# A change to a kernel

A Trainium2 kernel in raw Bass. Each change is traced through the code before it is run; then its result is given, and at the end why.

## The inputs

From the reference program:

~~~python
kernel_name = 'mk_conv_preact_d2_conv_nchw256_r4_b4fd0d'
~~~

The reference program's inputs, by name, type and shape:

~~~text
x: float32 [8, 64, 24, 24]
L0_conv_w_off: float32 [128, 64, 3, 3]
L0_conv_gamma: float32 [64]
L0_conv_beta: float32 [64]
L0_conv_w_pw: float32 [64, 64]
L1_conv_w1: float32 [8, 64]
L1_conv_b1: float32 [8]
L1_conv_w2: float32 [64, 8]
L1_conv_b2: float32 [64]
~~~

## The kernel

This version passes the check below. Parts that the changes do not touch are left out, as marked.

~~~python
import concourse.bass as bass
from concourse import mybir
from contextlib import ExitStack
def deform_conv_then_covariance_attention(nc, x, w_off, gamma, beta, w_pw, w1, b1, w2, b2, out):
    f32 = mybir.dt.float32
    i32 = mybir.dt.int32
    u32 = mybir.dt.uint32
    ALU = mybir.AluOpType
    ACT = mybir.ActivationFunctionType
    AXX = mybir.AxisListType.X
    MAX = bass.bass_isa.ReduceOp.max
    P = 128
    B, C, H, W = x.shape
    HID = w1.shape[0]
    T = B // 2
    PIX = H * W
    HH = H // 2
    Q = HH * W
    GR = W + 4
    GN = GR * GR
    GW = GR * (GR + 1)
    MR, MC = HH + 2, W + 2
    NP = HH // 2
    BANK = 512
    TP = Q // 3
    UNITS = 3 * T
    MAGIC = 1.5 * 2.0 ** 23
    ITERS = 5
    EPS = 1e-5
    HALF_BITS = 0x3F000000
    STATS = 6
    EARLY = range(1, 3)
# ... lines 33 to 36 left out
    with ctx:
        def sb(name, shape, dt=f32):
            return ctx.enter_context(nc.sbuf_tensor(name, shape, dt))
        def sem(name):
            return ctx.enter_context(nc.semaphore(name))
# ... lines 42 to 60 left out
        blockones = sb("ones_per_image", [P, P])
        wst = sb("w_pw_stacked", [P, C])
        ones = sb("ones", [P, P])
        id64 = sb("ident_per_image", [P, C])
# ... lines 65 to 116 left out
        sums = sb("bn_sums", [P, 2, 2])
        mom = sb("bn_moments", [P, 2])
# ... lines 119 to 124 left out
        rsum = sb("relu_sums", [P, B])
        srn = sb("sum_rows", [B, C])
        sapart = sb("sum_rows_apart", [B, B, C])
        mc = sb("x1_mean", [P, T])
        dev2 = sb("mean_deviation_squared", [P, T])
        dprod = sb("diagonal_products", [P, T, C])
        dsum = sb("second_moments", [P, T])
        q3 = sb("gn2_moment", [P, T])
        v3 = sb("gn2_var", [P, T])
        sd3 = sb("gn2_std", [P, T])
        rhs3 = sb("rstd_diagonals_and_shares", [P, T * C + T])
        vals = sb("rstd_and_mean_offset", [P, 2, T])
        tr = sb("trace", [P, T])
        rtr = sb("one_over_trace", [P, T])
        snorm = sb("sqrt_norm", [P, T])
        S = sb("ns_s", [P, T, C])
        X = sb("ns_u_and_factor", [P, T, 1 + C])
        vv = sb("pooled", [P, 2, T])
        hd = sb("hidden", [HID, 2, T])
        att = sb("attention", [P, T])
        ar = sb("attention_rstd", [P, T])
        s1 = sb("out_scale", [P, T])
        c1 = sb("out_shift", [P, T])
        yo = sb("result", [P, B, Q])
        gmap_d = nc.dram_tensor("gmap_scratch", [B * C, GN], f32).ap()
        off_d = nc.dram_tensor("offset_scratch", [P * B * Q, 2], f32).ap()
        off_dv = off_d.rearrange("(p b q) k -> p b (q k)", p=P, b=B)
        ps = ctx.enter_context(nc.psum_tensor("ps", [P, 8, BANK], f32))
        pstat = ps[:, 4, :]
        NS_BANK = (2, 6, 7, 3)
        Q_DVE, Q_ACT = (0, 2), (1, 3)
        XT_BANK = (0, 1, 2, 3, 5, 6)
        XT_ACT = (1, 3, 5)
        NAT_BANK = (5, 0, 1)
        pcov = ps[:, 7, 0:T * C].rearrange("p (t c) -> p t c", c=C)
        prow = ps[:, 3, 0:T * C].rearrange("p (t c) -> p t c", c=C)
        ptrace = ps[:, 3, T * C:T * C + T]
        places = pstat[:, 224:224 + Q]
        x_in = [sem(f"x_tile_in_{t}") for t in range(T)]
        w_in = sem("w_off_in")
        small_in = sem("small_inputs_in")
        wpn_zero = sem("w_pw_zeroed")
        pool_steps = sem("pool_steps")
        dve_steps = sem("dve_steps")
        act_steps = sem("act_steps")
        consts = sem("constants_ready")
# ... lines 171 to 203 left out
        late_steps = sem("dve_late_steps")
# ... lines 205 to 213 left out
        sums_ok = sem("bn_sums_ready")
# ... lines 215 to 217 left out
        rows_ok = sem("gather_rows_ready")
        slot_map_in = sem("slot_map_in")
        slot_off_in = sem("slot_offset_in")
        place_const_ok = sem("first_slot_place_constants_ready")
        place_steps = sem("first_slot_place_steps")
        place_ok = sem("first_slot_place_ready")
        slot_rc_ok = sem("first_slot_row_col_ready")
        tents_ok = sem("first_slot_tents_ready")
        weights_ok = sem("first_slot_weights_ready")
        bn_mv = sem("bn_moments_ready")
        bn_ps = sem("bn_channel_in_psum")
        bn_v = sem("bn_var_ready")
        bn_sd = sem("bn_std_ready")
        bn_ok = sem("bn_scale_ready")
        halfs_ok = sem("sum_of_halves_ready")
        xc_ok = sem("x_centered")
        xr_ok = sem("relu_out_ready")
        wst_ok = sem("w_pw_stacked_ready")
        pw_ok = sem("x1_t_in_psum")
        xt_act = sem("x1_t_copied_by_act")
        xt_dve = sem("x1_t_copied_by_dve")
        rs_ok = sem("relu_sums_ready")
        sums_ps = sem("x1_sums_in_psum")
        apart_ok = sem("sum_rows_apart_ready")
        mc_ok = sem("x1_mean_ready")
        gm_ps = sem("group_mean_in_psum")
        dev_ok = sem("mean_deviation_ready")
        cov_ps = sem("cov_in_psum")
        gn2_q = sem("gn2_moment_ready")
        gn2_vps = sem("gn2_var_in_psum")
        gn2_sd = sem("gn2_std_ready")
        rhs3_ok = sem("rstd_diagonals_ready")
        row_ps = sem("rstd_rows_in_psum")
        rtr_ok = sem("traces_ready")
        nat_ps = sem("x1_in_psum")
        nat_ok = sem("x1_ready")
        sn_ok = sem("sqrt_norm_ready")
        first_s_ok = sem("ns_first_s_ready")
        t_ok = sem("ns_factor_ready")
        q_ps = sem("ns_factor_squared_in_psum")
        q_ok = [sem(f"ns_factor_squared_ready_{k}") for k in range(2)]
        s_ps = sem("ns_next_s_in_psum")
        s_ok = sem("ns_next_s_ready")
# ... lines 261 to 271 left out
        class Steps:
            def __init__(self, eng, s, base=0, carrier=None):
                self.eng, self.s, self.base, self.n, self.carrier = eng, s, base, 0, carrier
            def then(self, ins):
                self.n = self.n + 1
                ins.then_inc(self.s, 1)
            def wait(self):
                self.eng.wait_ge(self.s, self.base + self.n)
                if self.carrier is not None:
                    self.eng.sem_inc(self.carrier, 1)
            def link(self, ins):
                self.then(ins)
                self.wait()
        def interior(b, p0, r0, c0):
            return gmap[p0:p0 + C, b, 0:GN].rearrange("p (r k) -> p r k", k=GR)[:, r0:r0 + H, c0:c0 + W]
        def conv_window(image_map, first, pairs):
            win = image_map[:, first:first + 2 * GR * pairs].rearrange("p (m k) -> p m k", k=2 * GR)
            return win[:, :, 0:2 * (GR - 2)].rearrange("p m (a k) -> p m a k", a=2)[:, :, :, 0:W]
        def windows(ap, n, step):
            return bass.AP(ap.tensor, ap.offset, [list(ap.ap[0]), [step, n]] + [list(d) for d in ap.ap[1:]])
        def level(t):
            return ps[:, NS_BANK[t], 0:1 + C]
        def rows(ap):
            return ap.rearrange("p (r k) -> p r k", k=W)
        def rows3(ap):
            return ap.rearrange("p d (r k) -> p d r k", k=W)
        chans, place, in_seven, image_row, offset_row, code = (found[:, j:j + 1] for j in range(6))
        in_half, first_row, at_W, row_bias, column_bias = (slp[:, 0:1], slp[:, 1:2], slp[:, 2:3], place_const[:, 0:1],
                                                           place_const[:, 1:2])
        magic, minus_magic, minus_two = (place_const[:, j:j + 1] for j in range(2, 5))
        def x_unit(u, first, cols):
            at = 2 * P * (u % 2) + first
            return ps[0:TP, XT_BANK[u // 2], at:at + cols]
        def xt_group(g):
            return xt[:, 2 * g:2 * g + 2].rearrange("p u h c -> p (u h c)"), ps[0:TP, XT_BANK[g], 0:4 * P]
# ... lines 307 to 309 left out
        def _(sp):
# ... lines 311 to 314 left out
            def copy_half_map(b):
                for hh in range(2):
                    first = GR * (1 + HH * hh) + 1
                    sp.dma_start(hmap[C * hh:C * hh + C, b].rearrange("p r k -> p (r k)"),
                                 gmap[0:C, b, first:first + MR * GR]).then_inc(half_map_in[b], 16)
            def save_map(b):
                sp.dma_start(gmap_d[bass.ds(b * C, C), :], gmap[0:C, b, 0:GN]).then_inc(gmap_saved, 16)
            def save_offsets(b):
                sp.wait_ge(off_ok, b + 1)
                sp.dma_start(off_dv[:, b, :], off[:, b].rearrange("p q k -> p (q k)")).then_inc(off_saved, 16)
# ... lines 325 to 345 left out
        def _(pool):
            steps = Steps(pool, pool_steps)
            nc.gpsimd.memset(gmap[:, :, 0:2 * GR + 2], 0.0).then_inc(maps_zero, 1)
            nc.gpsimd.memset(gmap[:, :, (H + 1) * GR + 2:GW], 0.0).then_inc(maps_zero, 1)
            nc.gpsimd.memset(windows(gmap[:, :, 3 * GR - 2:3 * GR + 2], H - 1, GR), 0.0).then_inc(maps_zero, 1)
            whole = dict(allow_small_or_imprecise_dtypes=True)
            steps.link(nc.gpsimd.iota(iotaq[:], [[1, B * Q]], base=0, channel_multiplier=0, **whole))
# ... lines 353 to 366 left out
            for hh in range(2):
                half = slice(C * hh, C * hh + C)
                pool.dma_start(wpn[half, half], w_pw).then_inc(small_in, 16)
                pool.dma_start(w1n[:, hh, :], w1).then_inc(small_in, 16)
                pool.dma_start(w2n[half, :], w2).then_inc(small_in, 16)
                pool.dma_start(gb[half, 0:1], gamma.rearrange("(c k) -> c k", k=1)).then_inc(small_in, 16)
# ... lines 373 to 381 left out
            def gather_map():
                nc.gpsimd.indirect_dma_start(slm[:].rearrange("p r k -> p (r k)"), None, gmap_d,
                                             bass.IndirectOffsetOnAxis(gidx[:, 1:2], 0)).then_inc(slot_map_in, 16)
            def gather_offset():
                nc.gpsimd.indirect_dma_start(slo[:], None, off_d, bass.IndirectOffsetOnAxis(gidx[:, 0:1], 0)
                                             ).then_inc(slot_off_in, 16)
# ... lines 388 to 411 left out
        def _(act):
            for par in range(2):
                act.dma_start(wn[C * par:C * par + C, :], w_off_rows[par]).then_inc(w_in, 16)
            def gn1_std(g, t0, t1):
                act.wait_ge(gn1_v, g)
                nc.scalar.activation(v1[:, t0:t1], v1[:, t0:t1], ACT.Sqrt, bias=eps[:]).then_inc(gn1_sd, 1)
            def normalised(b):
                t, src = b // 2, slice(C * (b % 2), C * (b % 2) + C)
                full = xp_[src, t, :].rearrange("p (r k) -> p r k", k=W)
                return full, dict(func=ACT.Identity, bias=nb1[src, t:t + 1], scale=r1[src, t:t + 1])
            def fill_gmap(b):
                if b == 0:
                    act.wait_ge(maps_zero, 3)
                full, gn = normalised(b)
                nc.scalar.activation(interior(b, 0, 2, 2), full, **gn).then_inc(gm_ok, 1)
            def left_differences(b, par):
                act.wait_ge(dx_ok, b + 1)
                if b >= 2:
                    act.wait_ge(image_done, b)
                nc.scalar.copy(rows3(hrow[:, par]), windows(dx[:, par, 0:HH, 0:W], 3, MC - 1)).then_inc(left_ok, 1)
                if b >= 2:
                    act.wait_ge(along, 4 * (b - 2) + 4)
                nc.scalar.copy(rows(mrow[:, par]), hmap[:, b, 0:HH, 1:1 + W]).then_inc(above_ok, 1)
            def positive_parts(b, par):
                act.wait_ge(conv_ok, b + 1)
                if b >= 2:
                    act.wait_ge(chosen, 2 * (b - 2) + 2)
                kq = ps[:, 2 * par:2 * par + 2, 0:Q].rearrange("p a (m k) -> p k a m", k=2)
                nc.scalar.activation(pos[:, par].rearrange("p k (a m) -> p k a m", a=2), kq,
                                     ACT.Relu).then_inc(pos_ok, 1)
            def save_offsets(b, par):
                flat = off[:, b].rearrange("p q k -> p (q k)")
                nc.scalar.copy(flat.rearrange("p (k n) -> p k n", k=2),
                               ps[:, 2 * par:2 * par + 2, 0:Q]).then_inc(off_ok, 1)
            def abs_parts(b, par):
                act.wait_ge(off_ok, b + 1)
                if b >= 2:
                    act.wait_ge(across, 2 * (b - 2) + 2)
                nc.scalar.activation(ab[:, par], off[:, b].rearrange("p q k -> p k q"), ACT.Abs).then_inc(abs_ok, 1)
            def far_mask(b):
                act.wait_ge(far_ok, b + 1)
                nc.scalar.activation(mask[:, b], far[:, b], ACT.Relu, bias=neg1[:],
                                     accum_out=excess[:, b:b + 1]).then_inc(mask_ok, 1)
            gn1_std(1, 0, 1)
            act.wait_ge(wtrans, 1)
            nc.scalar.copy(wt[:, 0:2, :].rearrange("p a n -> p (a n)"), ps[:, 5, 0:2 * P]).then_inc(pairs_ok, 1)
            act.wait_ge(gn1_ok, 1)
            fill_gmap(0)
            fill_gmap(1)
            act.wait_ge(wtrans, 2)
            nc.scalar.copy(wt[:, 3:6, :].rearrange("p a n -> p (a n)"), ps[:, 6, 0:3 * P]).then_inc(singles_ok, 1)
            for b in range(B):
                if b == 0:
# ... lines 465 to 488 left out
            nc.scalar.copy(w1t[:], ps[:, 7, P:P + HID])
            nc.scalar.copy(w2t[:], ps[0:HID, 7, 2 * P:3 * P]).then_inc(wready, 1)
            nc.scalar.activation(xmean[:], mv1[:, :, 0], ACT.Identity, scale=-1.0).then_inc(act_steps, 1)
            act.wait_ge(act_steps, 1)
            def center_x(t):
                nc.scalar.activation(xp_[:, t], xp_[:, t], ACT.Identity, bias=xmean[:, t:t + 1]).then_inc(xc_ok, 1)
            for t in range(2):
                center_x(t)
            act.wait_ge(places_ps, 1)
            act.wait_ge(rows_ok, 1)
            nc.scalar.activation(xr[:, 0], places, ACT.Sign, accum_out=counts[:, 1:2])
            nc.scalar.activation(xr[:, 1], mask[:, B - 1], ACT.Sign, accum_out=counts[:, 2:3]).then_inc(counts_ok, 1)
            act.wait_ge(place_const_ok, 5)
            slot_steps = Steps(act, place_steps)
# ... lines 503 to 506 left out
            nc.scalar.activation(slrc[:, 1:2], slrc[:, 0:1], ACT.Identity, bias=at_W,
                                 scale=-float(W)).then_inc(place_ok, 1)
            act.wait_ge(counts_ps, 1)
            nc.scalar.activation(mostrow[:], ps[0:1, 7, 0:P], ACT.Relu, bias=minus_two[0:1],
                                 accum_out=most[:]).then_inc(most_ok, 1)
            def sum_of_squares(g, b0, b1):
                act.wait_ge(zeroed, g + 1)
                nc.scalar.activation(x1[:, b0:b1], xd[:, b0:b1], ACT.Square,
                                     accum_out=sums[:, g, 1:2]).then_inc(sums_ok, 1)
            sum_of_squares(0, 0, STATS)
            center_x(2)
            act.wait_ge(positions_ok, 1)
            act.wait_ge(slot_rc_ok, 1)
            for k in range(2):
                last = nc.scalar.activation(stent[:, k], iotag[:], ACT.Abs, bias=slrc[:, k:k + 1], scale=-1.0)
            last.then_inc(act_steps, 1)
            act.wait_ge(act_steps, 2)
            nc.scalar.activation(stent[:], stent[:], ACT.Relu, bias=1.0, scale=-1.0).then_inc(tents_ok, 1)
            center_x(3)
            sum_of_squares(1, STATS, B)
            act.wait_ge(bn_v, 1)
            nc.scalar.activation(bnv[:, 0:1], bnv[:, 0:1], ACT.Sqrt, bias=eps[:], scale=-1.0).then_inc(bn_sd, 1)
            act.wait_ge(bn_ok, 1)
            for n, (b0, b1) in enumerate(((0, 1), (1, 2), (2, 4), (4, 6), (6, 8))):
                act.wait_ge(slot_put, n + 1)
                nc.scalar.activation(xr[:, b0:b1, :], xd[:, b0:b1, :], ACT.Relu, bias=bnv[:, 3:4],
                                     scale=bnv[:, 1:2]).then_inc(xr_ok, 1)
            for g in XT_ACT:
                act.wait_ge(pw_ok, g + 1)
                nc.scalar.copy(*xt_group(g)).then_inc(xt_act, 1)
            def copy_natural(j):
                act.wait_ge(nat_ps, j + 1)
                nc.scalar.activation(x1[:, j], ps[:, NAT_BANK[j % 3], 0:Q], ACT.Identity,
                                     bias=mv1[:, j // 2, 0:1]).then_inc(nat_ok, 1)
            for j in range(2):
                copy_natural(j)
            act.wait_ge(gn2_vps, 1)
            nc.scalar.activation(sd3[:], pstat[:, 48:48 + T], ACT.Sqrt, bias=eps[:], scale=0.5).then_inc(gn2_sd, 1)
            for j in range(2, 4):
                copy_natural(j)
            act.wait_ge(rtr_ok, 1)
            nc.scalar.activation(snorm[:], tr[:], ACT.Sqrt, scale=1.0 / PIX).then_inc(sn_ok, 1)
            nc.scalar.preload_act_table(ACT.Sigmoid)
            for k in range(ITERS - 1):
                for n, t in enumerate(Q_ACT):
                    act.wait_ge(q_ps, T * k + t + 1)
                    nc.scalar.copy(X[:, t], level(t)).then_inc(q_ok[1], 1)
                if k < ITERS - 2:
                    for t in range(T):
                        act.wait_ge(t_ok, T * (k + 1) + t + 1)
                        if k == 0:
                            act.wait_ge(u_ok, t + 1)
                        nc.scalar.copy(S[:, t], level(t)[:, 1:1 + C]).then_inc(s_ok, 1)
                if k in (1, 2):
                    copy_natural(3 + k)
            copy_natural(6)
            act.wait_ge(hid_ps, 1)
            nc.scalar.activation(hd[:], pstat[0:HID, 256:256 + B].rearrange("p (a n) -> p a n", a=2), ACT.Relu,
                                 bias=b1s[:]).then_inc(hid_ok, 1)
            copy_natural(7)
            act.wait_ge(att_ps, 1)
            nc.scalar.activation(att[:], pstat[:, 320:320 + T], ACT.Sigmoid, bias=b2s[:]).then_inc(att_ok, 1)
            act.wait_ge(out_scale_ok, 1)
            act.wait_ge(nat_ok, B)
            for y, x_now, t in ((yot[:, 1], x1t[:, 1], 1), (yo[:, B - 1], x1[:, B - 1], T - 1)):
                nc.scalar.activation(y, x_now, ACT.Identity, bias=c1[:, t:t + 1],
                                     scale=s1[:, t:t + 1]).then_inc(yo_ok[1], 1)
        @block.tensor
        def _(pe):
            mm = nc.tensor.matmul
            def stay_busy(n, bank):
                for _ in range(n):
                    mm(ps[:, bank, 0:P], ident[:], ident[:], start=True, stop=True)
            def gn1_group(g, t0, t1):
                pe.wait_ge(gn1_mv, g)
                n = 2 * (t1 - t0)
                rhs = mv1[:, t0:t1, :].rearrange("p t k -> p (t k)")
                mm(pstat[:, 2 * t0:2 * t0 + n], pairm[:], rhs, start=True, stop=True).then_inc(gn1_ps, 1)
            pe.wait_ge(ones_ok, 1)
            for n in (2, 2, 2, 2, 1):
# ... lines 587 to 592 left out
            def tap_to(rows, bank, at, k):
                return mm(ps[rows, bank, P * at:P * at + P], taps[:, k, :], ident[:], start=True, stop=True)
# ... lines 595 to 600 left out
            def conv(b, par, between=None):
# ... lines 602 to 604 left out
                else:
                    pe.wait_ge(first_shift_ok, 1)
                    pe.wait_ge(pairs_ok, 2)
                def tile(par_out, chunk, rows, slot, first, start, stop):
                    out = slice(C * par_out, C * par_out + C)
                    at = first + 2 * GR * (NP * chunk + 1 - par_out)
                    return mm(ps[out, 2 * par + chunk, 0:Q], wt[rows, slot, out], conv_window(gmap[rows, b], at, NP),
                              start=start, stop=stop)
# ... lines 613 to 632 left out
            nc.tensor.transpose(ps[:, 7, P:P + HID], w1n[:].rearrange("p a n -> p (a n)"), ident[0:HID, 0:HID])
            nc.tensor.transpose(ps[0:HID, 7, 2 * P:3 * P], w2n[:], ident[:]).then_inc(wtrans, 1)
            def start_unit(u):
                t, k = divmod(u, 3)
                pe.wait_ge(xc_ok, t + 1)
                for hh in range(2):
                    at = Q * hh + TP * k
                    mm(x_unit(u, P * hh, P), xp_[:, t, at:at + TP], ident[:], start=(u % 2 == 0 and hh == 0), stop=False)
            def finish_group(g):
                units = range(2 * g, 2 * g + 2)
                for u, par in [(u, par) for par in range(2) for u in units] if g == 0 else [
                        (u, par) for u in units for par in range(2)]:
                    t, k = divmod(u, 3)
                    pe.wait_ge(xr_ok, t + 2 if t else par + 1)
                    out = x_unit(u, 0, 2 * P).rearrange("p (h a c) -> p a h c", h=2, a=2)[:, par]
                    last = mm(out, xr[:, 2 * t + par, TP * k:TP * k + TP], wpt[:], start=False,
                              stop=(u % 2 == 1 and par == 1))
                last.then_inc(pw_ok, 1)
# ... lines 651 to 667 left out
            pe.wait_ge(bn_mv, 1)
            mm(pstat[:, 32:34], halfs[:], mom[:], start=True, stop=True).then_inc(bn_ps, 1)
            stay_busy(9, 7)
            def covariance(t):
                group = (3 * t + 2) // 2
                pe.wait_ge(xt_act, sum(g <= group for g in XT_ACT))
                pe.wait_ge(xt_dve, sum(g <= group for g in range(len(XT_BANK)) if g not in XT_ACT))
                for k in range(3):
                    for hh in range(2):
                        for par in range(2):
                            m = xt[:, 3 * t + k, hh, C * par:C * par + C]
                            last = mm(pcov[C * par:C * par + C, t], m, m, start=(t == 0 and k == 0 and hh == 0),
                                      stop=(t == T - 1 and k == 2 and hh == 1))
                return last
            def remove_means(t):
                pe.wait_ge(apart_ok, 1)
                for par in range(2):
                    mm(pcov[C * par:C * par + C, t], sapart[:, 2 * t + par], srn[:], start=False, stop=False)
            def natural(j, pieces=range(3)):
                if j >= 3:
                    pe.wait_ge(nat_ok, j - 2)
                t, hh = divmod(j, 2)
                for k in pieces:
                    last = nc.tensor.transpose(ps[:, NAT_BANK[j % 3], TP * k:TP * k + TP], xt[:, 3 * t + k, hh],
                                               ident[0:TP, 0:TP])
                if k == 2:
                    last.then_inc(nat_ps, 1)
# ... lines 695 to 701 left out
            pe.wait_ge(rs_ok, T)
            mm(pstat[0:B, 64:64 + C], rsum[:], wst[:], start=True, stop=True)
            for par in range(2):
                last = mm(pstat[C * par:C * par + C, 52:52 + T], wst[:], rsum[:, par:B:2], start=True, stop=True)
            last.then_inc(sums_ps, 1)
            finish_group(5)
            covariance(2)
            pe.wait_ge(mc_ok, 1)
            mm(pstat[:, 56:56 + T], pairm[:], mc[:], start=True, stop=True).then_inc(gm_ps, 1)
            for t in range(T):
                remove_means(t)
            covariance(3).then_inc(cov_ps, 1)
            natural(0)
            natural(1)
            stay_busy(2, 2)
            pe.wait_ge(gn2_q, 1)
            mm(pstat[:, 48:48 + T], pairm[:], q3[:], start=True, stop=True).then_inc(gn2_vps, 1)
            natural(2)
            natural(3)
            stay_busy(3, 2)
            pe.wait_ge(rhs3_ok, 1)
            mm(ps[:, 3, 0:T * C + T], blockones[:], rhs3[:], start=True, stop=True).then_inc(row_ps, 1)
            natural(4)
            natural(5)
            stay_busy(3, 2)
            factor, square, with_u = X[:, :, 1:1 + C], X[:, :, 1:1 + C], X[:]
            def products(t, out, left, right):
                for par in range(2):
                    h = slice(C * par, C * par + C)
                    last = mm(out[h], left[h, t], right[h, t], start=True, stop=True)
                return last
            for k in range(ITERS - 1):
                for t in range(T):
                    pe.wait_ge(t_ok, T * k + t + 1)
                    if k == 1:
                        pe.wait_ge(u_ok, t + 1)
                    if k:
                        pe.wait_ge(s_ok, T * (k - 1) + t + 1)
                    products(t, level(t), factor, with_u).then_inc(q_ps, 1)
                for t in range(T):
                    pe.wait_ge(q_ok[t % 2], 2 * k + t // 2 + 1)
                    if k:
                        products(t, level(t)[:, 1:1 + C], S, square).then_inc(s_ps, 1)
                    else:
# ... lines 746 to 756 left out
            mm(pstat[0:HID, 256:256 + B], w1t[:], vv[:].rearrange("p a n -> p (a n)"), start=True,
               stop=True).then_inc(hid_ps, 1)
            natural(7, range(2, 3))
            pe.wait_ge(hid_ok, 1)
# ... lines 761 to 765 left out
        def _(dve):
            v = nc.vector
            steps = Steps(dve, dve_steps)
            link, then, wait = steps.link, steps.then, steps.wait
            v.memset(ones[:], 1.0).then_inc(ones_ok, 1)
            for j in range(32):
# ... lines 772 to 774 left out
            then(v.memset(ident[:], 0.0))
            wait()
            link(v.transpose(lanet[:], lane[:]))
            for q in range(0, P, 32):
# ... lines 779 to 781 left out
            def later_constants():
                v.memset(wpn[:], 0.0).then_inc(wpn_zero, 1)
                v.memset(vv[:], 0.0)
                v.memset(X[:, :, 0:1], 1.0)
                v.memset(zero[:], 0.0)
                v.memset(neg1[:], -1.0).then_inc(image_done, 1)
            def over(m, k):
                g = m[:].rearrange("p (g k) -> p g k", k=k)
                return [g[:, :, j:j + 1].broadcast_to([P, P // k, k]) for j in range(k)]
            dve.wait_ge(consts, 1)
            v.tensor_tensor(pairm[:].rearrange("p (g k) -> p g k", k=2), *over(ident, 2), ALU.add).then_inc(mats, 1)
            def sum_of_halves():
                idh = ident[:].rearrange("p (h c) -> p h c", h=2)
                h0, h1 = (idh[:, j:j + 1, :].broadcast_to([P, 2, C]) for j in range(2))
                v.tensor_tensor(halfs[:].rearrange("p (h c) -> p h c", h=2), h0, h1, ALU.add).then_inc(halfs_ok, 1)
            def late_constants():
                link(v.tensor_tensor(id64[:], ident[:, 0:C], ident[:, C:P], ALU.add))
                then(v.tensor_scalar(id15[:], id64[:], 1.5, None, ALU.mult))
                dve.wait_ge(wready, 1)
                v.tensor_tensor(wst[:], wpt[:, 0:C], wpt[:, C:P], ALU.add).then_inc(wst_ok, 1)
            def gn1_mean_var(t0, t1):
                for t in range(t0, t1):
                    dve.wait_ge(x_in[t], 16)
                    for k in range(2):
                        then(v.bn_stats(st1[:, t, k, :], xp_[:, t, Q * k:Q * k + Q]))
                wait()
                for t in range(t0, t1):
                    last = v.bn_aggr(mv1[:, t, :], st1[:, t].rearrange("p a n -> p (a n)"))
                last.then_inc(gn1_mv, 1)
            def gn1_scale(g, t0, t1):
                dve.wait_ge(gn1_ps, g)
                view = pstat[:, 0:2 * T].rearrange("p (t k) -> p t k", t=T)[:, t0:t1, :]
                dev = dev1[:, t0:t1]
                link(v.scalar_tensor_tensor(dev, view[:, :, 0], -0.5, mv1[:, t0:t1, 0], ALU.mult, ALU.add))
                link(v.tensor_tensor(dev, dev, dev, ALU.mult))
                v.scalar_tensor_tensor(v1[:, t0:t1], view[:, :, 1], 0.5, dev, ALU.mult, ALU.add).then_inc(gn1_v, 1)
                dve.wait_ge(gn1_sd, g)
                link(v.reciprocal(r1[:, t0:t1], v1[:, t0:t1]))
                v.scalar_tensor_tensor(nb1[:, t0:t1], view[:, :, 0], -0.5, r1[:, t0:t1], ALU.mult,
                                       ALU.mult).then_inc(gn1_ok, 1)
# ... lines 822 to 828 left out
            dve.wait_ge(pairs_ok, 1)
            v.tensor_copy(wt[:, 2, :], ps[:, 5, 2 * P:3 * P]).then_inc(pairs_ok, 1)
            later_constants()
            gn1_mean_var(1, T)
            def differences(b, par):
                dve.wait_ge(half_map_in[b], 32)
                v.tensor_tensor(dx[:, par], hmap[:, b, :, 1:MC], hmap[:, b, :, 0:MC - 1],
                                ALU.subtract).then_inc(dx_ok, 1)
# ... lines 837 to 842 left out
                def largest_offset():
                    dve.wait_ge(abs_ok, b + 1)
                    v.tensor_tensor(far[:, b], ab[:, par, 0], ab[:, par, 1], ALU.max).then_inc(far_ok, 1)
# ... lines 846 to 881 left out
            def early_image(b, par):
# ... lines 883 to 900 left out
                dve.wait_ge(off_ok, b + 1)
                v.tensor_tensor(h[:, 0:2], h[:, 0:2], windows(off[:, b, :, 1], 2, 0), ALU.mult).then_inc(along, 1)
                dve.wait_ge(abs_ok, b + 1)
                v.tensor_tensor(far[:, b], ab[:, par, 0], ab[:, par, 1], ALU.max).then_inc(far_ok, 1)
# ... lines 905 to 909 left out
            def zero_far(g, b0, b1):
                v.scalar_tensor_tensor(xd[:, b0:b1], mask[:, b0:b1], 0.0, xd[:, b0:b1], ALU.is_equal, ALU.mult,
                                       accum_out=sums[:, g, 0:1]).then_inc(zeroed, 1)
            def locate_slot():
                dve.wait_ge(positions_ok, 1)
# ... lines 915 to 947 left out
            v.tensor_tensor(sw[:], stent[:, 0, :].unsqueeze(2).broadcast_to([P, H, W]),
                            stent[:, 1:2, :].broadcast_to([P, H, W]), ALU.mult).then_inc(weights_ok, 1)
            dve.wait_ge(most_ok, 1)
            more = v.value_load(most[0:1, :].bitcast(i32))
# ... lines 952 to 956 left out
            def find_slot(steps):
                link, then = steps.link, steps.then
                for dst, by, mark in ((row, W, then), (img, Q, link)):
                    mark(v.tensor_scalar(dst, at, 1.0 / by, 0.5 / by - 0.5, ALU.mult, ALU.add))
                for dst, mark in ((row, then), (img, link)):
                    mark(v.tensor_scalar(dst, dst, MAGIC, MAGIC, ALU.add, ALU.subtract))
                v.scalar_tensor_tensor(gidx[:, 0:1], at, 1.0, f_row0[:], ALU.add, ALU.add)
                v.scalar_tensor_tensor(gidx[:, 1:2], img, float(C), chan[:], ALU.mult, ALU.add).then_inc(rows_ok, 1)
                then(v.tensor_scalar(maskf, iotaf, at, None, ALU.is_equal))
                then(v.scalar_tensor_tensor(slr[:, 0:1], img, -float(HH), row, ALU.mult, ALU.add))
                link(v.scalar_tensor_tensor(slr[:, 1:2], row, -float(W), at, ALU.mult, ALU.add))
                link(v.tensor_tensor(slr[:], slr[:], rowcol0[:], ALU.add))
# ... lines 969 to 981 left out
                link(v.tensor_tensor(inner, inner, tent[:, 1:2, :].broadcast_to([P, H, W]), ALU.mult))
                link(v.reduce_sum(slrow[:], inner, AXX))
                link(v.scalar_tensor_tensor(spare[:, 0:W], slrow[:], 1.0, tent[:, 0, :], ALU.mult, ALU.mult,
                                            accum_out=slval[:]))
            with v.If(more > HALF_BITS):
                first = Steps(dve, after_steps)
                dve.wait_ge(slot_map_in, 16)
                dve.wait_ge(slot_rc_ok, 1)
                dve.wait_ge(sums_ok, 2)
                yof = yo[:].rearrange("p b q -> p (b q)")
                first.link(v.tensor_scalar(yof, farf, 1.0, None, ALU.is_gt))
                v.reduce_sum(count[:], yof, AXX).then_inc(count_ok, 1)
                dve.wait_ge(rounds_max_ok, 1)
                v.tensor_copy(mosti[:], rounds_max[:]).then_inc(rounds_ok, 1)
                dve.wait_ge(rounds_ok, 1)
                rounds = v.value_load(mosti[0:1, :])
                with v.Fori(0, rounds) as n:
                    PER = 21
                    again = Steps(dve, loop_steps, n * PER, carrier=dve_held)
# ... lines 1001 to 1004 left out
                    again.then(v.copy_predicated(farf, maskf.bitcast(i32), neg1[:].broadcast_to([P, B * Q])))
                    sample_slot(n + 2, again)
                    again.link(v.copy_predicated(xdf, maskf.bitcast(i32), slval[:].broadcast_to([P, B * Q])))
                    assert again.n == PER, again.n
                first.then(v.memset(maskf, 0.0))
                first.then(v.memset(counts[:, 0:1], 0.0))
                first.then(v.memset(sums[:, 1], 0.0))
                first.then(v.reduce_sum(sums[:, 0, 0:1], xdf, AXX))
                first.link(v.scalar_tensor_tensor(yof, xdf, 1.0, xdf, ALU.mult, ALU.mult, accum_out=sums[:, 0, 1:2]))
            late = Steps(dve, late_steps)
            link, then, wait = late.link, late.then, late.wait
            dve.wait_ge(sums_ok, 2)
            then(v.tensor_tensor(mom[:], sums[:, 0], sums[:, 1], ALU.add))
            dve.wait_ge(slot_map_in, 16)
            dve.wait_ge(counts_ok, 1)
            dve.wait_ge(weights_ok, 1)
            link(v.scalar_tensor_tensor(rows(yo[:, 0:2].rearrange("p b q -> p (b q)")), slm[:, 2:2 + H, 2:2 + W],
                                        counts[:, 0:1], sw[:], ALU.mult, ALU.mult, accum_out=slval[:]))
            v.tensor_tensor(mom[:, 0:1], mom[:, 0:1], slval[:], ALU.add)
            v.scalar_tensor_tensor(mom[:, 1:2], slval[:], slval[:], mom[:, 1:2], ALU.mult, ALU.add).then_inc(bn_mv, 1)
            def put_slot(b0, b1):
                v.copy_predicated(xd[:, b0:b1].rearrange("p b q -> p (b q)"),
                                  mask[:, b0:b1].rearrange("p b q -> p (b q)").bitcast(i32),
                                  slval[:].broadcast_to([P, (b1 - b0) * Q])).then_inc(slot_put, 1)
            put_slot(0, 1)
            dve.wait_ge(bn_ps, 1)
            link(v.tensor_scalar(g2[:], pstat[:, 32:34], -0.5 / (B * Q), None, ALU.mult))
            v.scalar_tensor_tensor(bnv[:, 0:1], g2[:, 0:1], g2[:, 0:1], g2[:, 1:2], ALU.mult,
# ... lines 1033 to 1038 left out
            for b in range(2, B, 2):
                put_slot(b, b + 2)
            def copy_group(g):
                dve.wait_ge(pw_ok, g + 1)
                v.tensor_copy(*xt_group(g)).then_inc(xt_dve, 1)
            def relu_sums(j):
                dve.wait_ge(xr_ok, j + 2)
                v.reduce_sum(rsum[:, 2 * j:2 * j + 2], xr[:, 2 * j:2 * j + 2], AXX).then_inc(rs_ok, 1)
            copy_group(0)
            relu_sums(0)
            relu_sums(1)
            copy_group(2)
            relu_sums(2)
            late_constants()
            relu_sums(3)
            copy_group(4)
            dve.wait_ge(sums_ps, 1)
            srow = pstat[0:B, 64:64 + C]
            v.tensor_scalar(srn[:], srow, -1.0 / PIX, None, ALU.mult)
            v.tensor_tensor(sapart[:], windows(srow, B, 0), ident[0:B, 0:B].unsqueeze(2).broadcast_to([B, B, C]),
                            ALU.mult).then_inc(apart_ok, 1)
            link(v.scalar_tensor_tensor(mc[:], pstat[:, 52:52 + T], 1.0 / PIX, mv1[:, :, 0], ALU.mult, ALU.add))
            dve.sem_inc(mc_ok, 1)
            dve.wait_ge(gm_ps, 1)
            gm2 = pstat[:, 56:56 + T]
            then(v.scalar_tensor_tensor(vals[:, 1], gm2, -0.5, mv1[:, :, 0], ALU.mult, ALU.add))
            link(v.scalar_tensor_tensor(mc[:], gm2, -0.5, mc[:], ALU.mult, ALU.add))
            then(v.tensor_tensor(dev2[:], mc[:], mc[:], ALU.mult))
            dve.wait_ge(cov_ps, 1)
            link(v.tensor_tensor(dprod[:], pcov, windows(id64[:], T, 0), ALU.mult))
            link(v.reduce_sum(dsum[:], dprod[:], AXX))
            v.scalar_tensor_tensor(q3[:], dsum[:], 1.0 / PIX, dev2[:], ALU.mult, ALU.add).then_inc(gn2_q, 1)
            dve.wait_ge(gn2_vps, 1)
            dve.wait_ge(gn2_sd, 1)
            link(v.reciprocal(vals[:, 0], sd3[:]))
            then(v.tensor_tensor(rhs3[:, 0:T * C].rearrange("p (t c) -> p t c", c=C), windows(id64[:], T, 0),
                                 vals[:, 0].unsqueeze(2).broadcast_to([P, T, C]), ALU.mult))
            link(v.tensor_tensor(v3[:], vals[:, 0], vals[:, 0], ALU.mult))
            v.tensor_tensor(rhs3[:, T * C:T * C + T], dsum[:], v3[:], ALU.mult).then_inc(rhs3_ok, 1)
            then(v.tensor_tensor(dprod[:], pcov, vals[:, 0].unsqueeze(2).broadcast_to([P, T, C]), ALU.mult))
            dve.wait_ge(row_ps, 1)
            then(v.reciprocal(rtr[:], ptrace))
            v.tensor_copy(tr[:], ptrace).then_inc(rtr_ok, 1)
            wait()
            def first_s(t):
                v.scalar_tensor_tensor(S[:, t], dprod[:, t], rtr[:, t:t + 1], prow[:, t], ALU.mult,
                                       ALU.mult).then_inc(first_s_ok, 1)
            def first_factor(t):
                dve.wait_ge(first_s_ok, t + 1)
                v.scalar_tensor_tensor(X[:, t, 1:1 + C], S[:, t], -0.5, id15[:], ALU.mult, ALU.add).then_inc(t_ok, 1)
            first_s(0)
            for t in range(1, T):
                first_s(t)
                first_factor(t - 1)
            first_factor(T - 1)
            for k in range(ITERS - 1):
# ... lines 1095 to 1097 left out
                for t in range(T):
# ... lines 1099 to 1101 left out
                    if k == 0:
                        v.tensor_copy(X[:, t, 0:1], level(t)[:, 0:1]).then_inc(u_ok, 1)
            v.tensor_tensor(rstd_offset[:], vals[:, 1], mv1[:, :, 0], ALU.subtract).then_inc(rstd_offset_ok, 1)
            dve.wait_ge(rstd_offset_ok, 1)
            v.tensor_tensor(rstd_offset[:], rstd_offset[:], vals[:, 0], ALU.mult).then_inc(rstd_offset_ok, 1)
            dve.wait_ge(vec_ps, 1)
            dve.wait_ge(sn_ok, 1)
            for par in range(2):
                h = slice(C * par, C * par + C)
# ... lines 1111 to 1117 left out
            then(v.tensor_tensor(c1[:], att[:], rstd_offset[:], ALU.mult))
            wait()
            v.tensor_scalar(s1[:], ar[:], 1.0, None, ALU.add).then_inc(out_scale_ok, 1)
            dve.wait_ge(out_scale_ok, 1)
            for y, x_now, t in ((yot[:, 0], x1t[:, 0], 0), (yot[:, 2], x1t[:, 2], 2), (yo[:, B - 2], x1[:, B - 2], 3)):
                v.tensor_scalar(y, x_now, s1[:, t:t + 1], c1[:, t:t + 1], ALU.mult, ALU.add).then_inc(yo_ok[0], 1)
_INS = ['x', 'L0_conv_w_off', 'L0_conv_gamma', 'L0_conv_beta', 'L0_conv_w_pw',
        'L1_conv_w1', 'L1_conv_b1', 'L1_conv_w2', 'L1_conv_b2']
_OUTS = [((8, 64, 24, 24), 'float32')]
def kernel(**inputs):
# ... lines 1128 to 1133 left out
    for name in _INS:
        a = _np.ascontiguousarray(inputs[name])
        arrays[f"in_{name}_dram"] = a
        args.append(nc.dram_tensor(f"in_{name}_dram", a.shape, _mybir.dt.from_np(a.dtype), kind="ExternalInput").ap())
    for i, (shape, dtype) in enumerate(_OUTS):
        dt = _mybir.dt.from_np(_np.dtype(dtype))
        args.append(nc.dram_tensor(f"out_{i}_dram", shape, dt, kind="ExternalOutput").ap())
# ... lines 1141 to 1144 left out
~~~

## The check

Each version is built for the chip and then run in the instruction-level simulator with its race detector on. The run must end, and the outputs must be finite and agree with the reference within bounds. A version can fail by a data race, a semaphore race, a deadlock, NaN or inf, wrong values, a read of memory that it has not written, or a refusal by the build. The simulator fills memory that was never written with NaN and refuses most reads of bytes that still belong to an earlier tile. The race detector takes semaphore waits and drains, with what follows from them, as order. Queue order serves between TensorE's matmuls and transposes, except in the row-tile case below; on another engine it does not order a compute instruction's write after an earlier compute instruction's read, whatever the distance. It also counts as data races, when nothing orders them, two engines on one PSUM bank and 32-partition quadrant, reads included; two matmuls from different row tiles of one tiling mode into one bank and quadrant; and two Pool instructions in which different Q7 cores both read or both write the same 16 partitions, the cores being counted from each operand's start partition. A wait on an engine's compute instruction covers its earlier compute instructions. Most reads of SBUF or PSUM bytes last written under another tensor's name are refused, padding included.

## Change 1, to the kernel above

~~~diff
--- before.py
+++ after.py
@@ -132,9 +132,11 @@
         q3 = sb("gn2_moment", [P, T])
         v3 = sb("gn2_var", [P, T])
         sd3 = sb("gn2_std", [P, T])
-        rhs3 = sb("rstd_diagonals_and_shares", [P, T * C + T])
+        rhs3 = sb("rstd_diagonals", [P, T, C])
+        share = sb("trace_shares", [P, T])
+        srt = sb("rstd_over_trace", [P, T])
+        covs = sb("cov", [P, T, C])
         vals = sb("rstd_and_mean_offset", [P, 2, T])
-        tr = sb("trace", [P, T])
         rtr = sb("one_over_trace", [P, T])
         snorm = sb("sqrt_norm", [P, T])
         S = sb("ns_s", [P, T, C])
@@ -151,14 +153,14 @@
         off_dv = off_d.rearrange("(p b q) k -> p b (q k)", p=P, b=B)
         ps = ctx.enter_context(nc.psum_tensor("ps", [P, 8, BANK], f32))
         pstat = ps[:, 4, :]
-        NS_BANK = (2, 6, 7, 3)
+        NS_BANK = (2, 7, 6, 3)
         Q_DVE, Q_ACT = (0, 2), (1, 3)
         XT_BANK = (0, 1, 2, 3, 5, 6)
-        XT_ACT = (1, 3, 5)
+        XT_ACT = (2, 4, 5)
         NAT_BANK = (5, 0, 1)
         pcov = ps[:, 7, 0:T * C].rearrange("p (t c) -> p t c", c=C)
-        prow = ps[:, 3, 0:T * C].rearrange("p (t c) -> p t c", c=C)
-        ptrace = ps[:, 3, T * C:T * C + T]
+        ptrace = pstat[:, 60:60 + T]
+        ROW_BANK = (2, 3)
         places = pstat[:, 224:224 + Q]
         x_in = [sem(f"x_tile_in_{t}") for t in range(T)]
         w_in = sem("w_off_in")
@@ -224,6 +226,7 @@
         slot_rc_ok = sem("first_slot_row_col_ready")
         tents_ok = sem("first_slot_tents_ready")
         weights_ok = sem("first_slot_weights_ready")
+        mom_ok = sem("bn_moments_without_slot_ready")
         bn_mv = sem("bn_moments_ready")
         bn_ps = sem("bn_channel_in_psum")
         bn_v = sem("bn_var_ready")
@@ -242,13 +245,16 @@
         mc_ok = sem("x1_mean_ready")
         gm_ps = sem("group_mean_in_psum")
         dev_ok = sem("mean_deviation_ready")
+        first_cov_ps = sem("cov_of_three_pairs_in_psum")
         cov_ps = sem("cov_in_psum")
+        cov_ok = sem("cov_in_sbuf")
+        share_ok = sem("trace_shares_ready")
+        trace_ps = sem("traces_in_psum")
         gn2_q = sem("gn2_moment_ready")
         gn2_vps = sem("gn2_var_in_psum")
         gn2_sd = sem("gn2_std_ready")
         rhs3_ok = sem("rstd_diagonals_ready")
         row_ps = sem("rstd_rows_in_psum")
-        rtr_ok = sem("traces_ready")
         nat_ps = sem("x1_in_psum")
         nat_ok = sem("x1_ready")
         sn_ok = sem("sqrt_norm_ready")
@@ -291,6 +297,12 @@
             return bass.AP(ap.tensor, ap.offset, [list(ap.ap[0]), [step, n]] + [list(d) for d in ap.ap[1:]])
         def level(t):
             return ps[:, NS_BANK[t], 0:1 + C]
+        def cov_of(t):
+            return pcov[:, t] if t < T - 1 else ps[:, 6, 0:C]
+        def row_pair(k):
+            return ps[:, ROW_BANK[k], 0:2 * C]
+        def row_of(t):
+            return row_pair(t // 2)[:, C * (t % 2):C * (t % 2) + C]
         def rows(ap):
             return ap.rearrange("p (r k) -> p r k", k=W)
         def rows3(ap):
@@ -524,6 +536,10 @@
             nc.scalar.activation(stent[:], stent[:], ACT.Relu, bias=1.0, scale=-1.0).then_inc(tents_ok, 1)
             center_x(3)
             sum_of_squares(1, STATS, B)
+            act.wait_ge(sums_ok, 2)
+            for k in range(2):
+                nc.scalar.activation(mom[:, k:k + 1], sums[:, 1, k:k + 1], ACT.Identity,
+                                     bias=sums[:, 0, k:k + 1]).then_inc(mom_ok, 1)
             act.wait_ge(bn_v, 1)
             nc.scalar.activation(bnv[:, 0:1], bnv[:, 0:1], ACT.Sqrt, bias=eps[:], scale=-1.0).then_inc(bn_sd, 1)
             act.wait_ge(bn_ok, 1)
@@ -538,14 +554,17 @@
                 act.wait_ge(nat_ps, j + 1)
                 nc.scalar.activation(x1[:, j], ps[:, NAT_BANK[j % 3], 0:Q], ACT.Identity,
                                      bias=mv1[:, j // 2, 0:1]).then_inc(nat_ok, 1)
-            for j in range(2):
-                copy_natural(j)
+            act.wait_ge(first_cov_ps, 1)
+            nc.scalar.copy(covs[:, 0:T - 1], pcov[:, 0:T - 1]).then_inc(cov_ok, 1)
+            act.wait_ge(cov_ps, 1)
+            nc.scalar.copy(covs[:, T - 1], cov_of(T - 1)).then_inc(cov_ok, 1)
+            copy_natural(0)
             act.wait_ge(gn2_vps, 1)
             nc.scalar.activation(sd3[:], pstat[:, 48:48 + T], ACT.Sqrt, bias=eps[:], scale=0.5).then_inc(gn2_sd, 1)
-            for j in range(2, 4):
+            for j in range(1, 4):
                 copy_natural(j)
-            act.wait_ge(rtr_ok, 1)
-            nc.scalar.activation(snorm[:], tr[:], ACT.Sqrt, scale=1.0 / PIX).then_inc(sn_ok, 1)
+            act.wait_ge(trace_ps, 1)
+            nc.scalar.activation(snorm[:], ptrace, ACT.Sqrt, scale=1.0 / PIX).then_inc(sn_ok, 1)
             nc.scalar.preload_act_table(ACT.Sigmoid)
             for k in range(ITERS - 1):
                 for n, t in enumerate(Q_ACT):
@@ -676,13 +695,17 @@
                     for hh in range(2):
                         for par in range(2):
                             m = xt[:, 3 * t + k, hh, C * par:C * par + C]
-                            last = mm(pcov[C * par:C * par + C, t], m, m, start=(t == 0 and k == 0 and hh == 0),
+                            last = mm(cov_of(t)[C * par:C * par + C], m, m, start=(t == 0 and k == 0 and hh == 0),
                                       stop=(t == T - 1 and k == 2 and hh == 1))
                 return last
             def remove_means(t):
                 pe.wait_ge(apart_ok, 1)
+                if t == T - 1:
+                    pe.wait_ge(xt_act, len(XT_ACT))
                 for par in range(2):
-                    mm(pcov[C * par:C * par + C, t], sapart[:, 2 * t + par], srn[:], start=False, stop=False)
+                    last = mm(cov_of(t)[C * par:C * par + C], sapart[:, 2 * t + par], srn[:], start=(t == T - 1),
+                              stop=(t == T - 2))
+                return last
             def natural(j, pieces=range(3)):
                 if j >= 3:
                     pe.wait_ge(nat_ok, j - 2)
@@ -708,22 +731,25 @@
             covariance(2)
             pe.wait_ge(mc_ok, 1)
             mm(pstat[:, 56:56 + T], pairm[:], mc[:], start=True, stop=True).then_inc(gm_ps, 1)
-            for t in range(T):
-                remove_means(t)
+            for t in range(T - 1):
+                last = remove_means(t)
+            last.then_inc(first_cov_ps, 1)
+            remove_means(T - 1)
             covariance(3).then_inc(cov_ps, 1)
             natural(0)
             natural(1)
-            stay_busy(2, 2)
             pe.wait_ge(gn2_q, 1)
             mm(pstat[:, 48:48 + T], pairm[:], q3[:], start=True, stop=True).then_inc(gn2_vps, 1)
             natural(2)
             natural(3)
-            stay_busy(3, 2)
-            pe.wait_ge(rhs3_ok, 1)
-            mm(ps[:, 3, 0:T * C + T], blockones[:], rhs3[:], start=True, stop=True).then_inc(row_ps, 1)
+            pe.wait_ge(share_ok, 1)
+            mm(ptrace, blockones[:], share[:], start=True, stop=True).then_inc(trace_ps, 1)
+            for k in range(2):
+                pe.wait_ge(rhs3_ok, k + 1)
+                mm(row_pair(k), blockones[:], rhs3[:, 2 * k:2 * k + 2].rearrange("p t c -> p (t c)"), start=True,
+                   stop=True).then_inc(row_ps, 1)
             natural(4)
             natural(5)
-            stay_busy(3, 2)
             factor, square, with_u = X[:, :, 1:1 + C], X[:, :, 1:1 + C], X[:]
             def products(t, out, left, right):
                 for par in range(2):
@@ -733,6 +759,8 @@
             for k in range(ITERS - 1):
                 for t in range(T):
                     pe.wait_ge(t_ok, T * k + t + 1)
+                    if k == 0:
+                        pe.wait_ge(first_s_ok, min(t + 2, T))
                     if k == 1:
                         pe.wait_ge(u_ok, t + 1)
                     if k:
@@ -988,6 +1016,7 @@
                 dve.wait_ge(slot_map_in, 16)
                 dve.wait_ge(slot_rc_ok, 1)
                 dve.wait_ge(sums_ok, 2)
+                dve.wait_ge(mom_ok, 2)
                 yof = yo[:].rearrange("p b q -> p (b q)")
                 first.link(v.tensor_scalar(yof, farf, 1.0, None, ALU.is_gt))
                 v.reduce_sum(count[:], yof, AXX).then_inc(count_ok, 1)
@@ -1011,15 +1040,15 @@
                 first.then(v.memset(sums[:, 1], 0.0))
                 first.then(v.reduce_sum(sums[:, 0, 0:1], xdf, AXX))
                 first.link(v.scalar_tensor_tensor(yof, xdf, 1.0, xdf, ALU.mult, ALU.mult, accum_out=sums[:, 0, 1:2]))
+                first.link(v.tensor_tensor(mom[:], sums[:, 0], sums[:, 1], ALU.add))
             late = Steps(dve, late_steps)
             link, then, wait = late.link, late.then, late.wait
-            dve.wait_ge(sums_ok, 2)
-            then(v.tensor_tensor(mom[:], sums[:, 0], sums[:, 1], ALU.add))
             dve.wait_ge(slot_map_in, 16)
             dve.wait_ge(counts_ok, 1)
             dve.wait_ge(weights_ok, 1)
             link(v.scalar_tensor_tensor(rows(yo[:, 0:2].rearrange("p b q -> p (b q)")), slm[:, 2:2 + H, 2:2 + W],
                                         counts[:, 0:1], sw[:], ALU.mult, ALU.mult, accum_out=slval[:]))
+            dve.wait_ge(mom_ok, 2)
             v.tensor_tensor(mom[:, 0:1], mom[:, 0:1], slval[:], ALU.add)
             v.scalar_tensor_tensor(mom[:, 1:2], slval[:], slval[:], mom[:, 1:2], ALU.mult, ALU.add).then_inc(bn_mv, 1)
             def put_slot(b0, b1):
@@ -1045,13 +1074,12 @@
                 dve.wait_ge(xr_ok, j + 2)
                 v.reduce_sum(rsum[:, 2 * j:2 * j + 2], xr[:, 2 * j:2 * j + 2], AXX).then_inc(rs_ok, 1)
             copy_group(0)
-            relu_sums(0)
-            relu_sums(1)
-            copy_group(2)
-            relu_sums(2)
+            copy_group(1)
+            for j in range(3):
+                relu_sums(j)
             late_constants()
             relu_sums(3)
-            copy_group(4)
+            copy_group(3)
             dve.wait_ge(sums_ps, 1)
             srow = pstat[0:B, 64:64 + C]
             v.tensor_scalar(srn[:], srow, -1.0 / PIX, None, ALU.mult)
@@ -1064,24 +1092,32 @@
             then(v.scalar_tensor_tensor(vals[:, 1], gm2, -0.5, mv1[:, :, 0], ALU.mult, ALU.add))
             link(v.scalar_tensor_tensor(mc[:], gm2, -0.5, mc[:], ALU.mult, ALU.add))
             then(v.tensor_tensor(dev2[:], mc[:], mc[:], ALU.mult))
+            def diagonal(t):
+                return v.scalar_tensor_tensor(dprod[:, t], cov_of(t), 1.0, id64[:], ALU.mult, ALU.mult,
+                                              accum_out=dsum[:, t:t + 1])
+            dve.wait_ge(first_cov_ps, 1)
+            for t in range(T - 1):
+                then(diagonal(t))
             dve.wait_ge(cov_ps, 1)
-            link(v.tensor_tensor(dprod[:], pcov, windows(id64[:], T, 0), ALU.mult))
-            link(v.reduce_sum(dsum[:], dprod[:], AXX))
+            link(diagonal(T - 1))
             v.scalar_tensor_tensor(q3[:], dsum[:], 1.0 / PIX, dev2[:], ALU.mult, ALU.add).then_inc(gn2_q, 1)
             dve.wait_ge(gn2_vps, 1)
+            link(v.tensor_scalar(v3[:], pstat[:, 48:48 + T], 0.5, EPS, ALU.mult, ALU.add))
+            then(v.reciprocal(v3[:], v3[:]))
             dve.wait_ge(gn2_sd, 1)
             link(v.reciprocal(vals[:, 0], sd3[:]))
-            then(v.tensor_tensor(rhs3[:, 0:T * C].rearrange("p (t c) -> p t c", c=C), windows(id64[:], T, 0),
-                                 vals[:, 0].unsqueeze(2).broadcast_to([P, T, C]), ALU.mult))
-            link(v.tensor_tensor(v3[:], vals[:, 0], vals[:, 0], ALU.mult))
-            v.tensor_tensor(rhs3[:, T * C:T * C + T], dsum[:], v3[:], ALU.mult).then_inc(rhs3_ok, 1)
-            then(v.tensor_tensor(dprod[:], pcov, vals[:, 0].unsqueeze(2).broadcast_to([P, T, C]), ALU.mult))
-            dve.wait_ge(row_ps, 1)
-            then(v.reciprocal(rtr[:], ptrace))
-            v.tensor_copy(tr[:], ptrace).then_inc(rtr_ok, 1)
-            wait()
+            v.tensor_tensor(share[:], dsum[:], v3[:], ALU.mult).then_inc(share_ok, 1)
+            for k in range(2):
+                pair = slice(2 * k, 2 * k + 2)
+                v.tensor_tensor(rhs3[:, pair], windows(id64[:], 2, 0),
+                                vals[:, 0, pair].unsqueeze(2).broadcast_to([P, 2, C]), ALU.mult).then_inc(rhs3_ok, 1)
+            dve.wait_ge(trace_ps, 1)
+            link(v.reciprocal(rtr[:], ptrace))
+            link(v.tensor_tensor(srt[:], rtr[:], vals[:, 0], ALU.mult))
             def first_s(t):
-                v.scalar_tensor_tensor(S[:, t], dprod[:, t], rtr[:, t:t + 1], prow[:, t], ALU.mult,
+                dve.wait_ge(cov_ok, 1 + t // (T - 1))
+                dve.wait_ge(row_ps, t // 2 + 1)
+                v.scalar_tensor_tensor(S[:, t], covs[:, t], srt[:, t:t + 1], row_of(t), ALU.mult,
                                        ALU.mult).then_inc(first_s_ok, 1)
             def first_factor(t):
                 dve.wait_ge(first_s_ok, t + 1)
~~~

### Trace

1. The diff in order.
 - Buffers: `rhs3` becomes [P,T,C]; `share`, `srt`, `covs` are new; `tr` goes.
 - `NS_BANK` swaps: level(1) is bank 7, level(2) bank 6. `XT_ACT` is (2,4,5). `ptrace` moves to bank 4 columns 60-63. `ROW_BANK` is (2,3).
 - Semaphores added: `mom_ok`, `first_cov_ps`, `cov_ok`, `share_ok`, `trace_ps`; removed: `rtr_ok`.
 - Helpers: `cov_of(3)` is bank 6 columns 0-63, other t stay in bank 7; `row_pair`, `row_of` are in banks 2 and 3.
 - ScalarE: computes `mom`, copies `covs` from PSUM, takes `snorm` from `ptrace`.
 - TensorE: t=3 accumulates in bank 6; share product and two row products; `stay_busy` lines go; `first_s_ok` wait added at k=0.
 - VectorE: `mom` add moves into the If; copy groups become 0,1,3; `diagonal`, `v3`, `share`, `srt`, `first_s` are reworked.

2. xt groups. `covariance(t)` uses group (3t+2)//2 = 1, 2, 4, 5. With XT_ACT (2,4,5) the `xt_act` thresholds are 0, 1, 2, 3, and the `xt_dve` thresholds are 2, 2, 3, 3. ScalarE copies 2, 4, 5 in that order and VectorE 0, 1, 3, each after `pw_ok` g+1. The groups needed per t are as before. The placement of covariance(0) and (1) lies in left-out lines 695 to 701. `copy_group(3)` needs only finish_group(3), and covariance(2) follows finish_group(5), so no cycle appears in the printed lines.

3. Is bank 6 free when `remove_means(3)` writes it with start=True? Group 5 sat there; the added `pe.wait_ge(xt_act, len(XT_ACT))` waits for all three ScalarE copies, group 5 last. The par=0 product clears quadrants 0-1 and par=1 quadrants 2-3, as the Trainium skill's PSUM page gives for a `first_mm` zero region. covariance(3) then has start=False throughout and adds onto those columns. In bank 7 the start stays at t=0, k=0, hh=0, and the last matmuls, `remove_means(2)`, carry stop=True. Sums come out right.

4. Banks 2 and 3 for the row products. Group 2 (bank 2, ScalarE) was awaited at covariance(1), group 3 (bank 3, VectorE) at covariance(2). `first_s(0)` and `first_s(1)` read bank 2 after `row_ps` 1; `first_s(2)` and `first_s(3)` read bank 3 after `row_ps` 2. PE's level(0) write to bank 2 waits `first_s_ok` 2; level(1) in bank 7 waits 3; level(2) in bank 6 waits 4; level(3) in bank 3 waits 4. `first_s(3)` waited `cov_ok` 2, so both ScalarE cov copies precede the bank 6 write; `first_s(0)` waited `cov_ok` 1 for bank 7. Those PE writes are ordered.

5. `mom`. ScalarE's `sum_of_squares(1)` waits `zeroed` 2, then `act.wait_ge(sums_ok, 2)` closes its own accumulators; two Identity activations write `mom` columns 0 and 1. In the If, VectorE waits `mom_ok` 2 before `memset(sums[:, 1])`, and the rewritten `mom` is linked. Outside it, `dve.wait_ge(mom_ok, 2)` stands before the slot add. Ordered both ways.

6. Covariance readers in bank 7. TensorE increments `first_cov_ps` after `remove_means(2)`. Two engines wake on that one increment. ScalarE: `act.wait_ge(first_cov_ps, 1)` then `nc.scalar.copy(covs[:, 0:T - 1], pcov[:, 0:T - 1])`, reading bank 7, partitions 0-127, columns 0-191. VectorE: `dve.wait_ge(first_cov_ps, 1)` then `diagonal(0)`, `diagonal(1)`, `diagonal(2)`, each reading `cov_of(t)` in bank 7, all four quadrants.

 Question: does anything order the copy against the diagonals? In one direction VectorE would need `cov_ok` before `diagonal`; its only wait on `cov_ok` is inside `first_s`, well later. In the other direction ScalarE would need an increment made after a diagonal; those increments go to `late_steps` and `gn2_q`. ScalarE's waits between its last xt copy and this copy are `first_cov_ps` alone, and `gn2_vps` comes only afterwards. Nothing orders them. The Trainium skill's PSUM page says ScalarE-read with VectorE-read on one bank and quadrant raises `PSUM_COLLISION` even at disjoint columns, and the check counts reads.

7. The same shape recurs in bank 6: `cov_ps` releases both `nc.scalar.copy(covs[:, T - 1], cov_of(T - 1))` and `link(diagonal(T - 1))`, with no semaphore between.

8. Bank 4, columns 48-51. ScalarE computes `sd3` from `pstat[:, 48:48 + T]` after `gn2_vps`; VectorE now reads the same columns for `v3` after `gn2_vps`, and only then waits `gn2_sd`. In the kernel above, VectorE waited `gn2_sd` and touched only `sd3`. This pair is also unordered.

9. `ptrace`. `trace_ps` releases ScalarE's `snorm` activation and VectorE's `link(v.reciprocal(rtr[:], ptrace))` together. The removed `tr` copy in SBUF with its `rtr_ok` increment had kept ScalarE out of PSUM here. Unordered again. By contrast, at k=0 ScalarE's read of level(t) into `S` waits `u_ok`, after VectorE's read of the same bank, so that pair is fenced.

10. Remaining numerics. `v3` = 1/(0.5·var + EPS), linked before use through the later `link(v.reciprocal(vals[:, 0], sd3[:]))`, equals the former square of the rstd. `srt` times cov times the row gives the same product as before. `share` reads linked `dsum` and `v3`. `rhs3` pairs are written before their `rhs3_ok`. Every new buffer is written under its own name before it is read; operands are legal, with one PSUM tensor at most per VectorE instruction (`covs` in SBUF is what lets `row_of` be the sole one). Each new wait has a producer and no cycle of waits appears, so no deadlock shows.

11. Weighing. Values and progress look right. Four pairs of ScalarE and VectorE reads share a PSUM bank and all quadrants with no order, and this holds on every schedule because no semaphore chain joins them. The first met is bank 7 after `first_cov_ps`. The forecast is a data race as a PSUM bank conflict.

Verdict before the run: it fails with a data race (chance of passing: 4 in 100).

### Result

The version failed with a data race.

~~~text
PsumBankConflict: PSUM bank conflict (core 0): Activation READ(ps) and the earlier DVE READ(ps) both use PSUM bank 7, partitions 0-31, and nothing orders them: the earlier instruction is DVE instruction #204 and engine Activation is only synchronized with DVE instructions through #198.
Prior Instruction I-1591 : DVE TensorScalarPtr out=[dt.float32@diagonal_products_set+128:[[256, 128], [1, 64]], dt.float32@second_moments_set+2:[[4, 128], [1, 1]]] in=[dt.float32@ps_set+3712:[[4096, 128], [1, 64]], 1, dt.float32@ident_per_image_set:[[64, 128], [1, 64]]] op0=AluOpType.mult reverse0=False op1=AluOpType.mult reverse1=False apply_transpose=False is_tensor_scalar_addr=False is_scalar_tensor_tensor=True is_tensor_tensor_scan=False negate_second_output=False  update:S[dve_late_steps]++1
Current Instruction I-403 : ACT TensorCopy wait:S[cov_of_three_pairs_in_psum]>=1 out=[dt.float32@cov_set:[[256, 128], [1, 192]]] in=[dt.float32@ps_set+3584:[[4096, 128], [1, 192]]]  update:S[cov_in_sbuf]++1
~~~

## Trying a fix

Step 6 found it: DVE #204, I-1591, `diagonal(2)` (`ps_set+3712`, bank 7 column 128), against ACT I-403's 192-column `covs` copy; ACT covers DVE only through #198. The repair must order every ScalarE and VectorE read pair, including those of steps 7, 8 and 9.

~~~diff
--- before.py
+++ after.py
@@ -564,5 +564,5 @@
             for j in range(1, 4):
                 copy_natural(j)
-            act.wait_ge(trace_ps, 1)
+            act.wait_ge(first_s_ok, 1)
             nc.scalar.activation(snorm[:], ptrace, ACT.Sqrt, scale=1.0 / PIX).then_inc(sn_ok, 1)
             nc.scalar.preload_act_table(ACT.Sigmoid)
@@ -1096,14 +1096,13 @@
                 return v.scalar_tensor_tensor(dprod[:, t], cov_of(t), 1.0, id64[:], ALU.mult, ALU.mult,
                                               accum_out=dsum[:, t:t + 1])
-            dve.wait_ge(first_cov_ps, 1)
+            dve.wait_ge(cov_ok, 1)
             for t in range(T - 1):
                 then(diagonal(t))
-            dve.wait_ge(cov_ps, 1)
+            dve.wait_ge(cov_ok, 2)
             link(diagonal(T - 1))
             v.scalar_tensor_tensor(q3[:], dsum[:], 1.0 / PIX, dev2[:], ALU.mult, ALU.add).then_inc(gn2_q, 1)
-            dve.wait_ge(gn2_vps, 1)
+            dve.wait_ge(gn2_sd, 1)
             link(v.tensor_scalar(v3[:], pstat[:, 48:48 + T], 0.5, EPS, ALU.mult, ALU.add))
             then(v.reciprocal(v3[:], v3[:]))
-            dve.wait_ge(gn2_sd, 1)
             link(v.reciprocal(vals[:, 0], sd3[:]))
             v.tensor_tensor(share[:], dsum[:], v3[:], ALU.mult).then_inc(share_ok, 1)
~~~

Each `cov_ok` increment follows one ScalarE copy, `gn2_sd` follows the `sd3` read, and `first_s_ok` 1 follows the linked reciprocal of `ptrace`. All four pairs become ordered, and the TensorE writes stay covered through these waits. ScalarE produces `cov_ok` and `gn2_sd` without needing the diagonals or `v3`, and `first_s(0)` needs nothing from `snorm`, so no cycle appears. The remaining risk is a later fault that the first stop hid, likely around the left-out Newton-Schulz lines. Chance of passing: 85 in 100.

The patched version passed the check.

The run confirms that the changed waits together pass; none was tested alone, and the patched version was not run on a chip. One statement of the try is wrong: `gn2_sd` does need the diagonals, through `gn2_q` and `gn2_vps`. There is still no cycle, because the diagonals wait only on `cov_ok`. The patch cures the fault: real waits now order each pair. It gives up the overlap of each diagonal with ScalarE's `covs` copy from the same bank, of `v3` with `sd3`, and of `snorm` with the reciprocal of `ptrace`. The ScalarE copies, `diagonal` and the new banks stay.

## Why change 1 failed

The check decides the case, and the Trainium skill's PSUM page agrees with it: two engines on one bank and quadrant need an order between them, reads included. A shared wait on TensorE gives none.

In the kernel above ScalarE read no covariance; VectorE alone read `pcov`, so its own queue kept these reads apart.

A run on a chip would be harmed wherever the streams overlap: the page measured that colliding reads mostly get wrong data, in a smaller share of the elements for reads of less than a whole bank. This kernel itself was not run on one.

The trace in hindsight. The forecast was right, and step 6 decided it. Steps 7, 8 and 9 hold by the printed code, but the message did not reach their pairs, and no run shows them failing alone. The patched version orders them with `cov_ok` 2, the earlier wait for `gn2_sd`, and `first_s_ok` 1. Step 2 left the place of `covariance(0)` and `covariance(1)` open, in left-out lines; the verdict did not rest on it.

To carry over. When a change lets two engines access one PSUM bank and 32-partition quadrant, check that semaphore waits order the accesses, directly or through another engine; one TensorE increment that releases both ScalarE and VectorE does not order their reads against each other, and two reads collide too.
